# Prologue layer-norm: inverse standard deviation moved from ScalarE to GpSimd, tiles re-split between VectorE and ScalarE, first adjacency loads issued later

A Trainium2 kernel in raw Bass, reviewed for correctness before it was run.

## The reference

~~~python
import numpy as np
import jax
import jax.numpy as jnp
def _softmax(x, axis=-1):
    return jax.nn.softmax(x, axis=axis)
def _gelu(x):
    return jax.nn.gelu(x, approximate=True)
def _silu(x):
    return jax.nn.silu(x)
def _sigmoid(x):
    return jax.nn.sigmoid(x)
def _layernorm(x, axis=-1, eps=1e-05):
    m = jnp.mean(x, axis=axis, keepdims=True)
    v = jnp.var(x, axis=axis, keepdims=True)
    return (x - m) / jnp.sqrt(v + eps)
def _scatter_add(tgt, idx, src, axis=0):
    return tgt.at[idx].add(src)
def _segment_sum(src, seg, n):
    return jax.ops.segment_sum(src, seg, n)
kernel_name = 'mk_adj_preln_d2_adj_r2_1492f6'
def setup_inputs(seed: int=0):
    np.random.seed(seed)
    _w = jnp.asarray
    def _rec_inputs():
        import jax
        import jax.numpy as jnp
        _gk = jax.random.key(seed)
        x = -0.0005207 + 1.001 * jax.random.normal(jax.random.fold_in(_gk, 1), (8192, 128), jnp.float32)
        _a = jax.random.bernoulli(jax.random.fold_in(_gk, 2), 0.000244141, (8192, 8192))
        _a = jnp.logical_or(_a, jnp.swapaxes(_a, -1, -2))
        _a = jnp.logical_or(_a, jnp.eye(8192, dtype=bool))
        _af = _a.astype(jnp.float32)
        adj = _af
        return (x, adj)
    x, adj = _rec_inputs()
    def _L0_gnn_setup():
        import jax, jax.numpy as jnp
        import numpy as np
        NEG_INF = -9000000000000000.0
        ALPHA = 0.2
        key = jax.random.key(seed)
        ks = jax.random.split(key, 8)
        N, F = (4096, 128)
        h = jax.random.normal(ks[0], (N, F), dtype=jnp.float32)
        adj = jax.random.randint(ks[1], (N, N), 0, 2).astype(jnp.float32)
        W = jax.random.normal(ks[2], (F, F), dtype=jnp.float32) * 0.05
        a = jax.random.normal(ks[3], (2 * F, 1), dtype=jnp.float32) * 0.05
        w_ih = jax.random.normal(ks[4], (3 * F, F), dtype=jnp.float32) * 0.05
        w_hh = jax.random.normal(ks[5], (3 * F, F), dtype=jnp.float32) * 0.05
        b_ih = jax.random.normal(ks[6], (3 * F,), dtype=jnp.float32) * 0.05
        b_hh = jax.random.normal(ks[7], (3 * F,), dtype=jnp.float32) * 0.05
        return {'h': h, 'adj': adj, 'W': W, 'a': a, 'w_ih': w_ih, 'w_hh': w_hh, 'b_ih': b_ih, 'b_hh': b_hh}
    _L0_gnn_all = _L0_gnn_setup()
    _L0_gnn_in = {k: v for k, v in _L0_gnn_all.items() if k in ('W', 'a', 'w_ih', 'w_hh', 'b_ih', 'b_hh')}
    del _L0_gnn_all
    def _L1_gnn_setup():
        import jax, jax.numpy as jnp
        import numpy as np
        N_NODES = 8192
        D_FEAT = 128
        key = jax.random.key(seed)
        k1, k2, k3 = jax.random.split(key, 3)
        x = jax.random.normal(k1, (N_NODES, D_FEAT), dtype=jnp.float32)
        adj_matrix = jax.random.uniform(k2, (N_NODES, N_NODES), dtype=jnp.float32) / N_NODES
        W = jax.random.normal(k3, (D_FEAT, D_FEAT), dtype=jnp.float32) / np.sqrt(D_FEAT)
        b = jnp.zeros((D_FEAT,), dtype=jnp.float32)
        return {'x': x, 'adj_matrix': adj_matrix, 'W': W, 'b': b}
    _L1_gnn_all = _L1_gnn_setup()
    _L1_gnn_in = {k: v for k, v in _L1_gnn_all.items() if k in ('W', 'b')}
    del _L1_gnn_all
    return {'x': x, 'adj': adj, 'L0_gnn_W': _L0_gnn_in['W'], 'L0_gnn_a': _L0_gnn_in['a'], 'L0_gnn_w_ih': _L0_gnn_in['w_ih'], 'L0_gnn_w_hh': _L0_gnn_in['w_hh'], 'L0_gnn_b_ih': _L0_gnn_in['b_ih'], 'L0_gnn_b_hh': _L0_gnn_in['b_hh'], 'L1_gnn_W': _L1_gnn_in['W'], 'L1_gnn_b': _L1_gnn_in['b']}
def reference(x, adj, L0_gnn_W, L0_gnn_a, L0_gnn_w_ih, L0_gnn_w_hh, L0_gnn_b_ih, L0_gnn_b_hh, L1_gnn_W, L1_gnn_b):
    import jax
    import jax.numpy as jnp
    def _L0_gnn_ref(h, adj, W, a, w_ih, w_hh, b_ih, b_hh):
        import jax, jax.numpy as jnp
        import numpy as np
        NEG_INF = -9000000000000000.0
        ALPHA = 0.2
        F_out = W.shape[1]
        Wh = h @ W
        src = Wh @ a[:F_out]
        dst = Wh @ a[F_out:]
        e = jax.nn.leaky_relu(src + dst.T, ALPHA)
        att = jnp.where(adj > 0, e, NEG_INF)
        att = jax.nn.softmax(att, axis=1)
        h_prime = att @ Wh
        gi = h_prime @ w_ih.T + b_ih
        gh = h @ w_hh.T + b_hh
        i_r, i_z, i_n = jnp.split(gi, 3, axis=1)
        h_r, h_z, h_n = jnp.split(gh, 3, axis=1)
        r = jax.nn.sigmoid(i_r + h_r)
        z = jax.nn.sigmoid(i_z + h_z)
        n = jnp.tanh(i_n + r * h_n)
        return (1.0 - z) * n + z * h
    def _L1_gnn_ref(x, adj_matrix, W, b):
        import jax, jax.numpy as jnp
        import numpy as np
        N_NODES = 8192
        D_FEAT = 128
        h = jnp.einsum('nd,ed->ne', x, W) + b
        return jnp.matmul(adj_matrix, h)
    h = jnp.maximum(_layernorm(x, axis=-1), 0.0)
    x = x + _L0_gnn_ref(h, adj, L0_gnn_W, L0_gnn_a, L0_gnn_w_ih, L0_gnn_w_hh, L0_gnn_b_ih, L0_gnn_b_hh)
    h = jnp.maximum(_layernorm(x, axis=-1), 0.0)
    x = x + _L1_gnn_ref(h, adj, L1_gnn_W, L1_gnn_b)
    return x
_drawn_inputs = setup_inputs
def setup_inputs(seed=0):
    import zlib
    import numpy as np
    out = dict(_drawn_inputs(seed))
    spreads = {'L1_gnn_b': (0.0, 0.1)}
    factors = {'L0_gnn_a': 8.0, 'L0_gnn_b_hh': 4.693}
    for name, (base, spread) in spreads.items():
        noise = np.random.default_rng([zlib.crc32(name.encode()), seed]).standard_normal(out[name].shape)
        drawn = base * np.exp(spread * noise) if base else spread * noise
        out[name] = jnp.asarray(drawn.astype(out[name].dtype))
    for name, factor in factors.items():
        out[name] = (out[name] * factor).astype(out[name].dtype)
    return out
~~~

## The kernel before

This version passed the check below.

Parts that the change does not touch are left out, as marked.

~~~python
from contextlib import ExitStack
import concourse.bass as bass
from concourse import mybir
N = 8192
F = 128
P = 128
NT = N // P
CH = 2048
NC = N // CH
GC = 512
NG = N // GC
GPC = CH // GC
NB = 4
LAG = 2
POOLED = (0, 3)
CREDIT = 1
SLOPE = 0.2
NEG = 9000000000000000.0
GSCALE = 128.0
GMOST = 256.0
GLEAST = 2.0 ** -6
LEAST = -3.0e38
EPS = 1e-5
RW = 256
NS = N // RW
JC = 16
CS = NT // JC
TW = F + 1
TC = 2 * TW + 2
TSCALE = 2048.0
MARK = 0.5
SPREAD = 12.0
WNORM = 2.0
STEEP = 2.0 ** 60
GRAIN = 2.0 ** -16
ON_ACT = 8
BY_DVE = 6
f32 = mybir.dt.float32
f16 = mybir.dt.float16
bf16 = mybir.dt.bfloat16
f8 = mybir.dt.float8e4
u32 = mybir.dt.uint32
u8 = mybir.dt.uint8
ALU = mybir.AluOpType
ACT = mybir.ActivationFunctionType
AX = mybir.AxisListType
def graph_layers(nc, xb, adj, adjb, w, wt, a, w_ih, w_hh, wiht, whht, b_ih, b_hh, w1, w1t, b1, out):
    outer = ExitStack()
    with outer:
        def sem(name):
            return outer.enter_context(nc.semaphore(name))
        redo = outer.enter_context(nc.sbuf_tensor("redo", [1, 1], mybir.dt.int32))
        binary_adjacency(nc, sem, redo, xb, adjb, w, wt, a, wiht, whht, b_ih, b_hh, w1t, b1, out)
        needed = nc.values_load(redo[0:1, 0:1], min_val=0, max_val=1)
        with nc.If(needed != 0):
            any_adjacency(nc, outer, xb, adj, w, a, w_ih, w_hh, b_ih, b_hh, w1, b1, out)
def binary_adjacency(nc, sem, redo, xb, adjb, w, wt, a, wiht, whht, b_ih, b_hh, w1t, b1, out):
    ctx = ExitStack()
    with ctx:
        def sb(name, shape, dt=f32):
            return ctx.enter_context(nc.sbuf_tensor(name, shape, dt))
        def ps(name, cols=512):
            return ctx.enter_context(nc.psum_tensor(name, [P, cols], f32))
        TB = sb("TB", [P, NT, 2, TC], f16)
        WG = sb("WG", [P, NT, F + 3])
        X = [sb(f"X{b}", [P, JC * RW]) for b in range(2)]
        M = sb("M", [P, 2 * CS, JC * RW // 4], u32)
        Y = [sb(f"Y{b}", [P, JC * RW // 4], u32) for b in range(2)]
        AE = sb("AE", [P, 4, TC])
        JK = sb("JK", [P, 8 * TW])
        R = sb("R", [P, 8, RW])
        X1, XT, HS, HT = [[R[:, i, :], R[:, j, :]] for i, j in ((0, 1), (5, 2), (6, 3), (7, 4))]
        SB = [sb(f"SB{b}", [P, RW]) for b in range(2)]
# ... lines 74 to 84 left out
        BI = sb("BI", [P, 5 * F], bf16)
# ... lines 86 to 88 left out
        wext = sb("wext", [P, F + 2])
        epst = sb("epst", [P, 1])
        half = sb("half", [P, 2])
        rden = sb("rden", [P, 2])
        st = sb("st", [P, 2, 6])
# ... lines 94 to 106 left out
        bad = sb("bad", [P, 8])
        wsq = sb("wsq", [P, 1])
        verdict = sb("verdict", [1, 1])
        H = M[:, :, :].rearrange("p c k -> p (c k)").bitcast(f32).rearrange("p (t f) -> p t f", f=F)
# ... lines 111 to 113 left out
        GS = WG[:, :, :].rearrange("p t f -> p (t f)")[:, 0:NT * F].bitcast(f16).rearrange("p (t f) -> p t f", f=2 * F)
        PB = [AEf[:, 0:8 * TW].rearrange("p (j f) -> p j f", f=TW),
              JK[:, :].rearrange("p (j f) -> p j f", f=TW)]
        YW = [X[0][:, :].bitcast(u32), X[1][:, :].bitcast(u32)]
        TBf = TB[:, :, :, :].rearrange("p j m c -> p (j m c)")
        YW += [TBf[:, k * 8192:(k + 1) * 8192].bitcast(u32) for k in range(2)]
        YB = [words.bitcast(f8) for words in YW]
        junk = JK[:, 0:JC * RW // 4].bitcast(u8)
        early_junk = R[:, 0:4, :].rearrange("p r k -> p (r k)").bitcast(u8)
        stx = JK[:, 0:NT * 6].rearrange("p (t k) -> p t k", k=6)
        mvx = JK[:, 400:400 + NT * 2].rearrange("p (t k) -> p t k", k=2)
        sdx = JK[:, 530:530 + NT]
        rsx = JK[:, 600:600 + NT]
        nmx = JK[:, 670:670 + NT]
        wtt = X1[0][:, 0:F]
# ... lines 129 to 140 left out
        h_d = nc.dram_tensor("h_rows", [P, NT, F], f32).ap()
        ht_d = nc.dram_tensor("h_columns", [P, N], f32).ap()
        s_d = nc.dram_tensor("s_row", [NT, P], f32).ap()
        y_d = nc.dram_tensor("mask_bytes", [NS, P, CS, JC * RW // 4], u32).ap()
        b_d = nc.dram_tensor("bias_parts", [3, 5, F], bf16).ap()
        x1_d = nc.dram_tensor("x_after_gat", [P, NT, F], f32).ap()
        A = [[ps(f"A{t}{m}") for m in range(2)] for t in range(2)]
        TG = ps("TG")
        GP = ps("GP", 1024)
        GQ = ps("GQ")
        GP3 = GP[:, :].rearrange("p (t f) -> p t f", f=512)
        GQ3 = GQ[:, 0:RW].rearrange("p (t f) -> p t f", f=F)
        WB = [A[0][0], A[0][1], A[1][0], A[1][1]]
        TP = [TG, GQ]
        PH2 = [A[0][0], A[0][1], A[1][0], A[1][1]]
        w_in, b_in, wt_in = sem("w_in"), sem("b_in"), sem("wt_in")
        p_x = [sem(f"p_x{q}") for q in range(8)]
        p_id, p_one, p_bias, p_wa, p_ab = sem("p_id"), sem("p_one"), sem("p_bias"), sem("p_wa"), sem("p_ab")
        p_st, p_mv, p_sd, p_rs, p_nm, p_hd, p_ha = (
            sem(n) for n in ("p_st", "p_mv", "p_sd", "p_rs", "p_nm", "p_hd", "p_ha"))
        p_tr, p_ht, p_wh, p_ev = sem("p_tr"), sem("p_ht"), sem("p_wh"), sem("p_ev")
        p_hout, p_htout, p_sout = sem("p_hout"), [sem(f"p_hto{b}") for b in range(4)], sem("p_sout")
        p_dg, p_sb, p_sbe = sem("p_dg"), sem("p_sb"), sem("p_sbe")
        p_dm, p_dmt, p_k, p_sq, p_exp = (sem(n) for n in ("p_dm", "p_dmt", "p_k", "p_sq", "p_exp"))
        p_nd = sem("p_nd")
        t_p, t_hi, t_lo, t_lop = sem("t_p"), sem("t_hi"), sem("t_lo"), sem("t_lop")
        t_sc = k_w = sem("t_sc")
        c_in = [sem(f"c_in{b}") for b in range(2)]
        c_st = [sem(f"c_st{b}") for b in range(2)]
        c_y, c_cnt, c_ua, c_ud, c_m1, c_m2, c_pe = (
            sem(n) for n in ("c_y", "c_cnt", "c_ua", "c_ud", "c_m1", "c_m2", "c_pe"))
        turn = sem("turn")
        s_in = [sem(f"s_in{b}") for b in range(2)]
        g_in = [sem(f"g_in{b}") for b in range(2)]
        e_t0, e_ev = sem("e_t0"), [sem(f"e_ev{t}") for t in range(2)]
        d_sum, d_n, d_rec, d_hp = sem("d_sum"), sem("d_n"), sem("d_rec"), sem("d_hp")
        g_a, g_1, g_b, g_2, d_rh, d_tmp, g_3 = (sem(n) for n in ("g_a", "g_1", "g_b", "g_2", "d_rh", "d_tmp", "g_3"))
        d_u, d_x1, d_st, d_mv, d_ve, g_rs, d_h2 = (
# ... lines 179 to 206 left out
            return words.bitcast(f8)[:, jj * RW:(jj + 1) * RW]
        with nc.Block() as block:
            @block.sync
            def _(sp):
                for q in range(8):
                    sp.dma_start(H[:, q * 8:(q + 1) * 8, :], xb[:, q * 8:(q + 1) * 8, :]).then_inc(p_x[q], 16)
                for dst, src in ((brow[0:3, :], b_ih.rearrange("(r c) -> r c", c=F)),
                                 (bhid, b_hh[0:2 * F].rearrange("(r c) -> r c", c=F)),
                                 (brow[3:4, :], b_hh[2 * F:3 * F].rearrange("(r c) -> r c", c=F)),
                                 (brow[4:5, :], b1.rearrange("(r c) -> r c", c=F))):
                    sp.dma_start(dst, src).then_inc(b_in, 16)
                sp.wait_ge(p_x[7], 16)
                for k in range(16):
                    sp.wait_ge(p_ht, k + 1)
                    sp.dma_start(ht_d[:, k * 512:(k + 1) * 512], hTq[k % 4]).then_inc(p_htout[k % 4], 16)
                    if k % 2:
                        q = k // 2
                        sp.dma_start(h_d[:, q * 8:(q + 1) * 8, :], H[:, q * 8:(q + 1) * 8, :]).then_inc(p_hout, 16)
                    if k in (3, 7):
                        b = k // 4
                        sp.dma_start(X[b][:, :], adjb[b, :, :]).then_inc(c_in[b], 16)
                    if k == 9:
                        sp.wait_ge(p_bias, 6)
                        for part in range(3):
                            sp.dma_start(b_d[part, :, :], bpart[part]).then_inc(b_in, 16)
                    if k == 13:
                        sp.wait_ge(b_in, 112)
                        sp.wait_ge(p_one, 1)
                        for part in range(3):
                            sp.dma_start(BI[32 * part:32 * part + 1, :],
                                         b_d[part, :, :].rearrange("r c -> (r c)").rearrange("(o n) -> o n", o=1)).then_inc(
                                             b_in, 16)
                sp.wait_ge(p_sq, 3)
                sp.dma_start(s_d, srow).then_inc(p_sout, 16)
                sp.wait_ge(p_sout, 16)
                sp.wait_ge(p_hout, 128)
                for b in range(4):
                    sp.wait_ge(p_htout[b], 64)
                s_all = s_d.rearrange("t p -> (t p)").rearrange("(o n) -> o n", o=1)
                def s_load(g, u):
                    sp.dma_start(SB[u][:, :], s_all[:, bass.ts(g, RW)].to_broadcast([P, RW])).then_inc(s_in[u], 16)
                def x1_store(q, u):
                    sp.wait_ge(d_x1, q + 1)
# ... lines 250 to 297 left out
                        y_load(k * 4 + b, b)
                        sp.wait_ge(q_o, k * 4 + b - 3)
                        x1_load(k * 4 + b - 2, b % 2)
                for t in range(NS - 2, NS):
                    sp.wait_ge(q_o, t - 1)
                    x1_load(t, t % 2)
            @block.gpsimd
            def _(pool):
                nc.gpsimd.memset(ident[:, :], 0.0).then_inc(p_id, 1)
                nc.gpsimd.memset(ones[:, :], 1.0)
                nc.gpsimd.memset(epst[:, :], EPS)
                nc.gpsimd.memset(half[:, :], -0.5)
                nc.gpsimd.memset(onesb[:, :], 1.0)
                nc.gpsimd.memset(BI[:, :], 0.0).then_inc(p_one, 1)
                pool.wait_ge(p_id, 1)
                nc.gpsimd.affine_select(out=ident[:, :], in_=ident[:, :], compare_op=ALU.not_equal, fill=1.0,
                                        base=0, pattern=[[-1, P]], channel_multiplier=1).then_inc(p_id, 1)
                nc.gpsimd.memset(WG[:, :, F + 2:F + 3], 1.0).then_inc(p_one, 1)
                pool.wait_ge(b_in, 64)
                nc.gpsimd.tensor_tensor(brow[0:2, :], brow[0:2, :], bhid, ALU.add).then_inc(p_bias, 1)
                src = [brow] + bres
                for k in range(3):
                    pool.wait_ge(p_bias, 2 * k + 1)
                    nc.gpsimd.tensor_copy(bpart[k], src[k]).then_inc(p_bias, 1)
                    if k < 2:
                        pool.wait_ge(p_bias, 2 * k + 2)
                        nc.gpsimd.tensor_tensor(bres[k], src[k], bpart[k], ALU.subtract).then_inc(p_bias, 1)
                pool.wait_ge(b_in, 112)
                nc.gpsimd.memset(TB[:, :, :, 2 * TW:2 * TW + 2], 1.0).then_inc(p_one, 1)
                for i in range(1, 16, 2):
                    j = i // 2 * 8
                    pool.wait_ge(t_hi, i + 1)
                    nc.gpsimd.tensor_tensor(TB[:, j:j + 8, 1, TW:2 * TW], PB[1], TB[:, j:j + 8, 1, 0:TW],
                                            ALU.subtract).then_inc(t_lop, 1)
                def slot(g, u, k):
                    if in_range(g, 2):
                        q = g - 2
                        pool.wait_ge(d_ve, q + 1)
                        nc.gpsimd.tensor_tensor(rstd[:, :], ve[:, :], half[:, :], ALU.pow).then_inc(g_rs, 1)
                each_row_block(pool, slot)
                for g in range(NS, NS + 2):
                    slot(g, g % 2, g // 2)
            @block.scalar
            def _(act):
                for c in range(2):
                    act.dma_start(acol[:, c:c + 1], a[c * F:(c + 1) * F, :]).then_inc(w_in, 16)
                act.dma_start(wtt, wt).then_inc(w_in, 16)
                act.dma_start(wext[:, 2:F + 2], w).then_inc(w_in, 16)
                act.dma_start(wihT[:, :], wiht).then_inc(wt_in, 16)
                act.dma_start(whhT[:, :], whht).then_inc(wt_in, 16)
                act.dma_start(w1T[:, :], w1t).then_inc(wt_in, 16)
                def column(k):
                    act.wait_ge(p_tr, k + 1)
                    wait(act, p_htout[k % 4], k // 4 * 16)
                    nc.scalar.activation(hTq[k % 4], TP[k % 2][:, :], ACT.Relu).then_inc(p_ht, 1)
                def features(k):
                    for b in range(2):
                        act.wait_ge(p_wh, 2 * k + b + 1)
                        t = k * 4 + b * 2
                        nc.scalar.activation(
                            WG[:, t:t + 2, 0:F + 2],
                            WB[(2 * k + b) % 4][:, 0:2 * (F + 2)].rearrange("p (t f) -> p t f", f=F + 2),
                            ACT.Copy).then_inc(p_ev, 1)
                def deviation(q):
                    act.wait_ge(p_mv, q + 1)
                    nc.scalar.activation(sdx[:, q * 8:(q + 1) * 8],
                                         mvx[:, q * 8:(q + 1) * 8, 1:2].rearrange("p t k -> p (t k)"), ACT.Sqrt,
                                         bias=epst[:, :]).then_inc(p_sd, 1)
                act.wait_ge(p_one, 1)
                deviation(0)
                for q in range(8):
                    if q < 7:
                        deviation(q + 1)
                    act.wait_ge(p_nm, q + 1)
                    for t in range(q * 8 + BY_DVE, q * 8 + 8):
                        ins = nc.scalar.activation(H[:, t, :], H[:, t, :], ACT.Identity, bias=nmx[:, t:t + 1],
                                                   scale=rsx[:, t:t + 1])
                    ins.then_inc(p_ha, 1)
                    if q == 7:
                        nc.scalar.activation(wsq[:, :], epst[:, :], ACT.Exp)
                    column(2 * q)
                    if q > 0:
                        features(2 * q - 1)
                    column(2 * q + 1)
                    features(2 * q)
                features(15)
                act.wait_ge(p_sb, 1)
                nc.scalar.activation(SB[0][:, :], GP[:, 512:512 + RW], ACT.Copy).then_inc(p_sbe, 1)
                act.wait_ge(p_k, 2)
                dcol = WG[:, :, 1:2].rearrange("p t f -> p (t f)")
                nc.scalar.activation(bt[:, :], dcol, ACT.Exp, bias=kt[:, 0:1]).then_inc(p_exp, 1)
                nc.scalar.activation(dt_[:, :], dcol, ACT.Exp, bias=kt[:, 1:2], scale=SLOPE).then_inc(p_exp, 1)
                act.wait_ge(p_sq, 2)
                nc.scalar.activation(ct[:, :], sk, ACT.Exp, scale=SLOPE - 1.0).then_inc(p_exp, 1)
                nc.scalar.activation(wsq[:, :], epst[:, :], ACT.Sigmoid)
                def table_high(i):
                    act.wait_ge(t_p, i + 1)
                    if i == 0:
                        act.wait_ge(p_one, 3)
                    j, m = i // 2 * 8, i % 2
                    nc.scalar.activation(TB[:, j:j + 8, m, 0:TW], PB[i % 2], ACT.Copy).then_inc(t_hi, 1)
                def sign_mask(g, u, k, c):
# ... lines 400 to 407 left out
                    for jj in range(first_on_act(g), JC):
                        j = c * JC + jj
                        ins = nc.scalar.activation(rows(mask1(c), jj), SB[u][:, :], ACT.Sigmoid, scale=STEEP,
                                                   bias=dsteep[:, j:j + 1], saturate=False)
                    ins.then_inc(c_ua, 1)
                def count(g, u, k, c):
# ... lines 414 to 474 left out
                    act.dma_start(out[:, bass.ts(t, 2), :], HS[u].rearrange("p (t f) -> p t f", f=F)).then_inc(
                        q_out[u], 16)
                with act.Fori(0, NS // 2) as k:
                    for u in range(2):
                        store(k * 2 + u, u)
                for u in range(2):
                    act.wait_ge(q_out[u], NS // 2 * 16)
            @block.vector
            def _(dve):
                def stats(q):
                    dve.wait_ge(p_x[q], 16)
                    for t in range(q * 8, q * 8 + 8):
                        ins = nc.vector.bn_stats(stx[:, t, :], H[:, t, :])
                    ins.then_inc(p_st, 1)
                    dve.wait_ge(p_st, q + 1)
                    for t in range(q * 8, q * 8 + 8):
                        ins = nc.vector.bn_aggr(mvx[:, t, :], stx[:, t, :])
                    ins.then_inc(p_mv, 1)
                def normalised(q):
                    dve.wait_ge(p_sd, q + 1)
                    at = slice(q * 8, q * 8 + 8)
                    nc.vector.reciprocal(rsx[:, at], sdx[:, at]).then_inc(p_rs, 1)
                    dve.wait_ge(p_rs, q + 1)
                    nc.vector.scalar_tensor_tensor(nmx[:, at], mvx[:, at, 0:1].rearrange("p t k -> p (t k)"), -1.0,
                                                   rsx[:, at], ALU.mult, ALU.mult).then_inc(p_nm, 1)
                    for t in range(q * 8, q * 8 + BY_DVE):
                        ins = nc.vector.tensor_scalar(H[:, t, :], H[:, t, :], mvx[:, t, 0:1], rsx[:, t:t + 1], ALU.subtract,
                                                      ALU.mult)
                        if t % 4 == 3:
                            ins.then_inc(p_hd, 1)
                    ins.then_inc(p_hd, 1)
                stats(0)
                for q in range(8):
                    if q < 7:
                        stats(q + 1)
                    normalised(q)
                    if q == 0:
                        dve.wait_ge(p_wa, 1)
                        nc.vector.tensor_copy(wext[:, 0:2], GP[:, 0:2]).then_inc(p_ab, 1)
                    if q == 3:
                        dve.wait_ge(p_ev, 1)
# ... lines 516 to 519 left out
                        for t in range(2):
                            ins = nc.vector.tensor_scalar(diag[:, t * P:(t + 1) * P], ident[:, :], sq0[:, t:t + 1], None,
                                                          ALU.mult)
                        ins.then_inc(p_dg, 1)
# ... lines 524 to 539 left out
                dve.wait_ge(p_dm, 1)
                nc.vector.tensor_scalar(dmb, ones[:, :], bad[:, 6:7], None, ALU.mult).then_inc(p_dm, 1)
                nc.vector.tensor_reduce(bad[:, 5:6], dcol, AX.X, ALU.min)
                nc.vector.tensor_scalar(nd[:, :], dcol, -1.0, None, ALU.mult)
                nc.vector.tensor_scalar(dq, dcol, GRAIN, GRAIN, ALU.add, ALU.subtract).then_inc(p_nd, 1)
                dve.wait_ge(p_nd, 1)
                nc.vector.tensor_scalar(dsteep[:, :], dq, STEEP, None, ALU.mult).then_inc(p_nd, 1)
                dve.wait_ge(p_dmt, 2)
                nc.vector.tensor_reduce(kt[:, 2:3], GP[:, 0:P], AX.X, ALU.max).then_inc(p_k, 1)
                dve.wait_ge(p_k, 1)
                nc.vector.tensor_scalar(kt[:, 0:1], kt[:, 2:3], -1.0, None, ALU.mult)
                nc.vector.tensor_scalar(kt[:, 1:2], kt[:, 2:3], -SLOPE, None, ALU.mult).then_inc(p_k, 1)
                nc.vector.tensor_scalar(sk, scol, kt[:, 2:3], 0.0, ALU.add, ALU.max).then_inc(p_sq, 1)
                nc.vector.tensor_copy(srow, GP[0:NT, P:2 * P]).then_inc(p_sq, 1)
                def table_product(i):
                    if i == 0:
                        for n, table in enumerate((bt, dt_)):
                            dve.wait_ge(p_exp, n + 1)
                            nc.vector.tensor_scalar(table[:, :], table[:, :], TSCALE, None, ALU.mult).then_inc(t_sc, 1)
                        dve.wait_ge(p_one, 2)
                        for b in range(2):
                            dve.wait_ge(p_htout[b], 64)
                        dve.wait_ge(t_sc, 2)
                    wait(dve, (t_lo, t_lop)[i % 2], i // 2)
                    j, m = i // 2 * 8, i % 2
                    by = (bt, dt_)[m][:, j:j + 8].rearrange("p (j o) -> p j o", o=1).to_broadcast([P, 8, TW])
                    nc.vector.tensor_tensor(PB[i % 2], WG[:, j:j + 8, 2:F + 3], by, ALU.mult).then_inc(t_p, 1)
                def table_low(i):
# ... lines 568 to 571 left out
                def compare(g, u, k, c):
# ... lines 573 to 580 left out
                    for jj in range(first_on_act(g)):
                        j = c * JC + jj
                        ins = nc.vector.tensor_scalar(rows(mask1(c), jj), SB[u][:, :], nd[:, j:j + 1], None, ALU.is_ge,
                                                      saturate=False)
                    ins.then_inc(c_ud, 1)
# ... lines 586 to 594 left out
                def attended(q):
# ... lines 596 to 608 left out
                    total = nm[:, :, F:F + 1].rearrange("p t f -> p (t f)")
                    nc.vector.reciprocal(rden[:, :], total).then_inc(d_rec, 1)
                    nc.vector.tensor_copy(den[:, bass.ts(q, 2)], total)
                    dve.wait_ge(d_rec, q + 1)
                    for t in range(2):
                        ins = nc.vector.tensor_scalar(hp[:, t * F:(t + 1) * F], nm[:, t, 0:F], rden[:, t:t + 1], None,
                                                      ALU.mult)
                    ins.then_inc(d_hp, 1)
# ... lines 617 to 622 left out
                def updated(q, u, n):
# ... lines 624 to 640 left out
                    ins.then_inc(d_st, 1)
                    dve.wait_ge(p_one, 1)
                    dve.wait_ge(d_st, q + 1)
                    for t in range(2):
                        ins = nc.vector.bn_aggr(mv[:, t, :], st[:, t, :])
                    ins.then_inc(d_mv, 1)
                    dve.wait_ge(d_mv, q + 1)
                    nc.vector.tensor_scalar(ve[:, :], mv[:, :, 1:2].rearrange("p t k -> p (t k)"), EPS, None,
                                            ALU.add).then_inc(d_ve, 1)
                def normed(q, u):
# ... lines 651 to 720 left out
                def judge():
                    dve.wait_ge(k_w, 3)
                    nc.vector.tensor_reduce(bad[:, 3:4], GP[:, 0:NS], AX.X, ALU.max).then_inc(k_v, 1)
                    nc.vector.tensor_reduce(bad[:, 4:5], GP[:, P:2 * P], AX.X, ALU.max).then_inc(k_v, 1)
                    nc.vector.tensor_scalar(bad[:, 7:8], bad[:, 0:1], GMOST * GSCALE, None, ALU.is_le).then_inc(k_v, 1)
                    limits = ((0, GLEAST * GSCALE, ALU.is_ge), (2, 2.0 ** -10, ALU.is_ge), (3, 0.5, ALU.is_le),
                              (4, WNORM, ALU.is_le), (5, SPREAD, ALU.is_le))
                    for n, (at, limit, op) in enumerate(limits):
                        dve.wait_ge(k_v, 10 + n)
                        nc.vector.scalar_tensor_tensor(bad[:, 7:8], bad[:, at:at + 1], limit, bad[:, 7:8], op,
                                                       ALU.mult).then_inc(k_v, 1)
                    dve.wait_ge(k_v, 15)
                    nc.vector.tensor_scalar(bad[:, 7:8], bad[:, 7:8], 0.5, None, ALU.is_lt).then_inc(k_v, 1)
                examine()
                for b in range(4):
# ... lines 736 to 740 left out
                dve.wait_ge(k_all, 1)
                nc.vector.tensor_scalar(verdict[:, :], TG[0:1, 0:1], 0.0, None, ALU.not_equal).then_inc(k_say, 1)
                dve.wait_ge(k_say, 1)
                nc.vector.tensor_copy(redo[:, :], verdict[:, :]).then_inc(k_say, 1)
            @block.tensor
            def _(pe):
                pe.wait_ge(w_in, 64)
                nc.tensor.matmul(GP[:, 0:2], wtt, acol, start=True, stop=True).then_inc(p_wa, 1)
                def weighted(k):
                    pe.wait_ge(p_ht, k + 1)
                    for b in range(2):
                        wait(pe, p_ev, 2 * k + b - 3)
                        for d in range(2):
                            at = d * (F + 2)
                            i = (b * 2 + d) * F
                            ins = nc.tensor.matmul(WB[(2 * k + b) % 4][:, at:at + F + 2], hTq[k % 4][:, i:i + F],
                                                   wext[:, :], start=True, stop=True)
                        ins.then_inc(p_wh, 1)
                pe.wait_ge(p_id, 2)
                pe.wait_ge(p_ab, 1)
                for k in range(16):
                    pe.wait_ge(p_hd, k + 1)
                    if k % 2:
                        pe.wait_ge(p_ha, k // 2 + 1)
                    wait(pe, p_ht, k - 1)
                    for t in range(4):
# ... lines 767 to 811 left out
                def projected(q):
                    pe.wait_ge(g_4, q + 1)
                    wait(pe, d_lo, q)
                    for t in range(2):
                        at = GQ[:, t * F:(t + 1) * F]
                        nc.tensor.matmul(at, onesb[:, :], BI[:, 4 * F:5 * F], start=(t == 0), stop=False,
                                         skip_group_check=True)
                        ins = nc.tensor.matmul(at, h2T[:, t * F:(t + 1) * F], w1T[:, :], start=False, stop=(t == 1),
                                               skip_group_check=True)
                    ins.then_inc(g_d, 1)
# ... lines 822 to 831 left out
                def slot(g, u, k):
                    for c in range(CS):
                        if isinstance(g, int) and g == 0:
                            pe.wait_ge(t_lo, 2 * (c + 1))
                            pe.wait_ge(t_lop, 2 * (c + 1))
                            if c == 0:
                                pe.wait_ge(p_one, 3)
                        pe.wait_ge(c_m2, g * CS + c + 1)
                        for t in range(2):
# ... lines 841 to 900 left out
def any_adjacency(nc, outer, xb, adj, w, a, w_ih, w_hh, b_ih, b_hh, w1, b1, out):
# ... lines 902 to 905 left out
    with ctx:
        def sb(name, shape, dt=f32):
            return ctx.enter_context(nc.sbuf_tensor("any_" + name, shape, dt))
        def ps(name):
            return ctx.enter_context(nc.psum_tensor("any_" + name, [P, 512], f32))
        def sem(name):
            return outer.enter_context(nc.semaphore("any_" + name))
        H = sb("H", [P, NT, F])
        WH = sb("WH", [P, NT, F + 2])
        DB = sb("DB", [P, N])
        Z = [sb(f"Z{b}", [P, N]) for b in range(2)]
        PT = [sb(f"PT{b}", [P, GC]) for b in range(NB)]
# ... lines 918 to 928 left out
        bsum = Z[1][0:1, 7 * F:9 * F]
        bias = sb("bias", [P, 4 * F])
        b1b = sb("b1b", [P, F])
        epst = sb("epst", [P, 1])
# ... lines 933 to 956 left out
        x1_dram = nc.dram_tensor("x_after_layer_0", [N, F], f32)
        x1_t = x1_dram.ap().rearrange("(t p) f -> t p f", p=P)
        TP = [ps(f"TP{b}") for b in range(NB)]
        TG = ps("TG")
        GP = ps("GP")
        OP = ps("OP")
        OQ = ps("OQ")
        ACC = [OP, OQ]
        s_in, s_id, s_tr, s_cp, s_v = (sem(n) for n in ("w_in", "w_id", "w_tr", "w_cp", "w_v"))
        with nc.Block() as block:
# ... lines 967 to 980 left out
            @block.gpsimd
            def _(pool):
                nc.gpsimd.memset(ident[:, :], 0.0).then_inc(s_id, 1)
                nc.gpsimd.memset(ones[:, :], 1.0).then_inc(s_id, 1)
                nc.gpsimd.memset(epst[:, :], EPS).then_inc(s_id, 1)
                nc.gpsimd.memset(half[:, :], -0.5).then_inc(s_id, 1)
                pool.wait_ge(s_id, 4)
                nc.gpsimd.affine_select(out=ident[:, :], in_=ident[:, :], compare_op=ALU.not_equal, fill=1.0,
                                        base=0, pattern=[[-1, P]], channel_multiplier=1).then_inc(s_id, 1)
# ... lines 990 to 1007 left out
            def _(dve):
# ... lines 1009 to 1017 left out
                nc.vector.tensor_copy(wext[:, F:F + 2], TG[:, 0:2]).then_inc(s_v, 1)
                nc.vector.tensor_copy(wab[:, :], TG[:, 1:2].to_broadcast([P, P])).then_inc(s_v, 1)
                dve.wait_ge(s_tr, 3)
                nc.vector.tensor_copy(bias[:, :], GP[:, :]).then_inc(s_v, 1)
                nc.vector.tensor_copy(b1b[:, :], OP[:, 0:F]).then_inc(s_v, 1)
        n_dve, n_std, n_hs, n_tr, n_hT, n_mm, n_wh, n_db = (
            sem(n) for n in ("n_dve", "n_std", "n_hs", "n_tr", "n_hT", "n_mm", "n_wh", "n_db"))
        B = 4
# ... lines 1026 to 1031 left out
        with nc.Block() as block:
            @block.vector
            def _(dve):
                dve.sem_inc(n_dve, CREDIT)
                with dve.Fori(0, NT // B) as k:
# ... lines 1037 to 1041 left out
                    dve.wait_ge(n_std, k + 1)
                    nc.vector.reciprocal(rsb, sdb).then_inc(n_dve, 1)
                    dve.wait_ge(n_dve, CREDIT + k * 6 + 5)
                    dve.wait_ge(n_tr, CREDIT + k)
# ... lines 1046 to 1049 left out
                    dve.wait_ge(n_dve, CREDIT + k * 6 + 6)
                    nc.vector.tensor_scalar(hb, hb, 0.0, None, ALU.max).then_inc(n_hs, 1)
                    dve.wait_ge(n_hs, k + 1)
                    nc.vector.tensor_scalar(H[:, bass.ts(k, B), :].rearrange("p b f -> p (b f)"), hb, 1.0, None,
# ... lines 1054 to 1061 left out
            def _(act):
                act.sem_inc(n_hT, CREDIT)
                with act.Fori(0, NT // B) as k:
                    act.wait_ge(n_dve, CREDIT + k * 6 + 4)
                    nc.scalar.activation(sdb, mvb[:, :, 1:2].rearrange("p b k -> p (b k)"), ACT.Sqrt,
                                         bias=epst[:, :]).then_inc(n_std, 1)
                    act.wait_ge(n_tr, CREDIT + k + 1)
                    act.wait_ge(n_mm, CREDIT + k)
# ... lines 1070 to 1106 left out
        KM, KV, KA, KP, KQ = 3, 13, 4, 4, 4
# ... lines 1108 to 1118 left out
        with nc.Block() as block:
# ... lines 1120 to 1140 left out
            def _(dve):
# ... lines 1142 to 1158 left out
                def shift(e):
# ... lines 1160 to 1162 left out
                    dve.wait_ge(a_max, e * KM + 2)
                    nc.vector.tensor_scalar(nm[:, :], nm[:, :], -1.0, None, ALU.mult).then_inc(a_max, 1)
                def leaky(e, u, c):
                    dve.wait_ge(a_x, e * NC + c + 1)
# ... lines 1167 to 1209 left out
                ORDER = ["v0", "root", "v1", "late", "g0", "v2", "l0", "g1", "v3", "max", "l1", "shift", "g2", "l2", "l3",
# ... lines 1211 to 1235 left out
            def _(pool):
                def step(g):
                    def done(ins):
                        ins.then_inc(g_q, 1)
                    pool.wait_ge(g_a, g * KA + 3)
                    done(nc.gpsimd.tensor_tensor(xp[:, :], hs[:, :], nn[:, :], ALU.subtract))
                    pool.wait_ge(g_q, g * KQ + 1)
                    done(nc.gpsimd.tensor_tensor(xp[:, :], xp[:, :], rz[:, F:2 * F], ALU.mult))
                    pool.wait_ge(g_q, g * KQ + 2)
                    done(nc.gpsimd.tensor_tensor(xp[:, :], xp[:, :], nn[:, :], ALU.add))
                    pool.wait_ge(g_q, g * KQ + 3)
                    pool.wait_ge(x_in, (g + 1) * 16)
                    wait(pool, x_out, g * 16)
                    done(nc.gpsimd.tensor_tensor(x1s[:, :], xp[:, :], xt[:, :], ALU.add))
                    pool.wait_ge(g_v, g * KV + 10)
                    nc.gpsimd.tensor_tensor(rstd[:, :], ve[:, :], half[:, :], ALU.pow).then_inc(g_r, 1)
                def mask(e, u, m, c):
                    pool.wait_ge(a_in[u][c], (m + 1) * 16)
                    nc.gpsimd.tensor_tensor(step_p[:, u * NC + c:u * NC + c + 1], half[:, :], half[:, :], ALU.add)
                    z = Z[u][:, c * CH:(c + 1) * CH]
                    nc.gpsimd.tensor_scalar(z, z, 0.0, -NEG, ALU.is_le, ALU.mult).then_inc(a_k, 1)
                def slot(T, u, n):
                    for what in ORDER:
# ... lines 1259 to 1263 left out
                ORDER = ["k0", "g", "k3"]
# ... lines 1265 to 1267 left out
            def _(act):
                def add(e, u, c):
                    act.wait_ge(a_v, e * NC + c + 1)
                    z = Z[u][:, c * CH:(c + 1) * CH]
                    nc.scalar.activation(z, z, ACT.Identity, bias=scol[:, :]).then_inc(a_x, 1)
                def add_max(e):
                    act.wait_ge(a_max, e * KM + 1)
                    nc.scalar.activation(mxs[:, :], mx[:, :], ACT.Identity, bias=scol[:, :]).then_inc(a_ms, 1)
                def exp(e, u, c):
                    act.wait_ge(a_l, e * NC + c + 1)
                    if c == 0:
                        act.wait_ge(a_max, (e + 1) * KM)
                    z = Z[u][:, c * CH:(c + 1) * CH]
                    nc.scalar.activation(z, z, ACT.Exp, bias=nm[:, :], accum_out=rs[u][:, c:c + 1]).then_inc(a_p, 1)
                def copy(T, c):
                    act.wait_ge(a_tr, T * NG + c + 1)
# ... lines 1284 to 1298 left out
                PLAN = {0: ["f2"], 1: ["late"], 2: ["f3"], 4: ["g0", "x0"], 5: ["x1"], 7: ["x2"], 8: ["g1"], 10: ["m", "x3"],
# ... lines 1300 to 1324 left out
            def _(pe):
# ... lines 1326 to 1360 left out
                PLAN = {0: (2, 2), 2: (2, 3), 4: (1, 0), 6: (1, 1)}
# ... lines 1362 to 1387 left out
        OB = [OP, GP]
        with nc.Block() as block:
# ... lines 1390 to 1439 left out
            @block.gpsimd
            def _(pool):
                def slot(T, u, n):
                    pool.wait_ge(l_o, T + 1)
                    pool.dma_start(out_t[T, :, :], ot[u]).then_inc(l_out[u], 16)
                pairs(pool, slot)
                for b in range(2):
                    pool.wait_ge(l_out[b], NT // 2 * 16)
_INS = ['xb', 'adj', 'adjb', 'L0_gnn_W', 'L0_gnn_WT', 'L0_gnn_a', 'L0_gnn_w_ih', 'L0_gnn_w_hh', 'L0_gnn_w_ihT', 'L0_gnn_w_hhT',
        'L0_gnn_b_ih', 'L0_gnn_b_hh', 'L1_gnn_W', 'L1_gnn_WT', 'L1_gnn_b']
_OUTS = [((P, NT, F), 'float32')]
def kernel(**inputs):
# ... lines 1452 to 1462 left out
    for name in _INS:
        arr = _np.ascontiguousarray(laid[name])
        arrays[f"in_{name}_dram"] = arr
        args.append(nc.dram_tensor(f"in_{name}_dram", arr.shape, _mybir.dt.from_np(arr.dtype),
                                   kind="ExternalInput").ap())
    for i, (shape, dtype) in enumerate(_OUTS):
        dt = _mybir.dt.from_np(_np.dtype(dtype))
        args.append(nc.dram_tensor(f"out_{i}_dram", shape, dt, kind="ExternalOutput").ap())
# ... lines 1471 to 1474 left out
~~~

## The change

The first layer norm no longer uses a ScalarE square root followed by a VectorE reciprocal. VectorE adds EPS to the variance and GpSimd raises the sum to the power -0.5, so ScalarE can load its Exp table at the start. ScalarE's freed time is spent on a third tile of every eight (`BY_DVE = 5`). The first two adjacency blocks are queued later, so that they do not compete with the prologue's DMAs.

~~~diff
--- before.py
+++ after.py
@@ -33,9 +33,9 @@
 WNORM = 2.0
 STEEP = 2.0 ** 60
 GRAIN = 2.0 ** -16
 ON_ACT = 8
-BY_DVE = 6
+BY_DVE = 5
 f32 = mybir.dt.float32
 f16 = mybir.dt.float16
 bf16 = mybir.dt.bfloat16
 f8 = mybir.dt.float8e4
@@ -155,10 +155,10 @@
         PH2 = [A[0][0], A[0][1], A[1][0], A[1][1]]
         w_in, b_in, wt_in = sem("w_in"), sem("b_in"), sem("wt_in")
         p_x = [sem(f"p_x{q}") for q in range(8)]
         p_id, p_one, p_bias, p_wa, p_ab = sem("p_id"), sem("p_one"), sem("p_bias"), sem("p_wa"), sem("p_ab")
-        p_st, p_mv, p_sd, p_rs, p_nm, p_hd, p_ha = (
-            sem(n) for n in ("p_st", "p_mv", "p_sd", "p_rs", "p_nm", "p_hd", "p_ha"))
+        p_st, p_mv, p_sd, p_nm, p_hd, p_ha = (
+            sem(n) for n in ("p_st", "p_mv", "p_sd", "p_nm", "p_hd", "p_ha"))
         p_tr, p_ht, p_wh, p_ev = sem("p_tr"), sem("p_ht"), sem("p_wh"), sem("p_ev")
         p_hout, p_htout, p_sout = sem("p_hout"), [sem(f"p_hto{b}") for b in range(4)], sem("p_sout")
         p_dg, p_sb, p_sbe = sem("p_dg"), sem("p_sb"), sem("p_sbe")
         p_dm, p_dmt, p_k, p_sq, p_exp = (sem(n) for n in ("p_dm", "p_dmt", "p_k", "p_sq", "p_exp"))
@@ -221,10 +221,10 @@
                     sp.dma_start(ht_d[:, k * 512:(k + 1) * 512], hTq[k % 4]).then_inc(p_htout[k % 4], 16)
                     if k % 2:
                         q = k // 2
                         sp.dma_start(h_d[:, q * 8:(q + 1) * 8, :], H[:, q * 8:(q + 1) * 8, :]).then_inc(p_hout, 16)
-                    if k in (3, 7):
-                        b = k // 4
+                    if k in (11, 15):
+                        b = k // 4 - 2
                         sp.dma_start(X[b][:, :], adjb[b, :, :]).then_inc(c_in[b], 16)
                     if k == 9:
                         sp.wait_ge(p_bias, 6)
                         for part in range(3):
@@ -312,8 +312,16 @@
                 pool.wait_ge(p_id, 1)
                 nc.gpsimd.affine_select(out=ident[:, :], in_=ident[:, :], compare_op=ALU.not_equal, fill=1.0,
                                         base=0, pattern=[[-1, P]], channel_multiplier=1).then_inc(p_id, 1)
                 nc.gpsimd.memset(WG[:, :, F + 2:F + 3], 1.0).then_inc(p_one, 1)
+                pool.wait_ge(p_one, 1)
+                def deviation(q):
+                    pool.wait_ge(p_sd, 2 * q + 1)
+                    at = slice(q * 8, q * 8 + 8)
+                    nc.gpsimd.tensor_tensor(rsx[:, at], sdx[:, at], half[:, 0:1].to_broadcast([P, 8]), ALU.pow).then_inc(
+                        p_sd, 1)
+                for q in range(4):
+                    deviation(q)
                 pool.wait_ge(b_in, 64)
                 nc.gpsimd.tensor_tensor(brow[0:2, :], brow[0:2, :], bhid, ALU.add).then_inc(p_bias, 1)
                 src = [brow] + bres
                 for k in range(3):
@@ -321,8 +329,10 @@
                     nc.gpsimd.tensor_copy(bpart[k], src[k]).then_inc(p_bias, 1)
                     if k < 2:
                         pool.wait_ge(p_bias, 2 * k + 2)
                         nc.gpsimd.tensor_tensor(bres[k], src[k], bpart[k], ALU.subtract).then_inc(p_bias, 1)
+                for q in range(4, 8):
+                    deviation(q)
                 pool.wait_ge(b_in, 112)
                 nc.gpsimd.memset(TB[:, :, :, 2 * TW:2 * TW + 2], 1.0).then_inc(p_one, 1)
                 for i in range(1, 16, 2):
                     j = i // 2 * 8
@@ -357,25 +367,16 @@
                         nc.scalar.activation(
                             WG[:, t:t + 2, 0:F + 2],
                             WB[(2 * k + b) % 4][:, 0:2 * (F + 2)].rearrange("p (t f) -> p t f", f=F + 2),
                             ACT.Copy).then_inc(p_ev, 1)
-                def deviation(q):
-                    act.wait_ge(p_mv, q + 1)
-                    nc.scalar.activation(sdx[:, q * 8:(q + 1) * 8],
-                                         mvx[:, q * 8:(q + 1) * 8, 1:2].rearrange("p t k -> p (t k)"), ACT.Sqrt,
-                                         bias=epst[:, :]).then_inc(p_sd, 1)
                 act.wait_ge(p_one, 1)
-                deviation(0)
+                nc.scalar.activation(wsq[:, :], epst[:, :], ACT.Exp)
                 for q in range(8):
-                    if q < 7:
-                        deviation(q + 1)
                     act.wait_ge(p_nm, q + 1)
                     for t in range(q * 8 + BY_DVE, q * 8 + 8):
                         ins = nc.scalar.activation(H[:, t, :], H[:, t, :], ACT.Identity, bias=nmx[:, t:t + 1],
                                                    scale=rsx[:, t:t + 1])
                     ins.then_inc(p_ha, 1)
-                    if q == 7:
-                        nc.scalar.activation(wsq[:, :], epst[:, :], ACT.Exp)
                     column(2 * q)
                     if q > 0:
                         features(2 * q - 1)
                     column(2 * q + 1)
@@ -489,13 +490,15 @@
                     dve.wait_ge(p_st, q + 1)
                     for t in range(q * 8, q * 8 + 8):
                         ins = nc.vector.bn_aggr(mvx[:, t, :], stx[:, t, :])
                     ins.then_inc(p_mv, 1)
+                    dve.wait_ge(p_mv, q + 1)
+                    nc.vector.tensor_scalar(sdx[:, q * 8:(q + 1) * 8],
+                                            mvx[:, q * 8:(q + 1) * 8, 1:2].rearrange("p t k -> p (t k)"), EPS, None,
+                                            ALU.add).then_inc(p_sd, 1)
                 def normalised(q):
-                    dve.wait_ge(p_sd, q + 1)
+                    dve.wait_ge(p_sd, 2 * q + 2)
                     at = slice(q * 8, q * 8 + 8)
-                    nc.vector.reciprocal(rsx[:, at], sdx[:, at]).then_inc(p_rs, 1)
-                    dve.wait_ge(p_rs, q + 1)
                     nc.vector.scalar_tensor_tensor(nmx[:, at], mvx[:, at, 0:1].rearrange("p t k -> p (t k)"), -1.0,
                                                    rsx[:, at], ALU.mult, ALU.mult).then_inc(p_nm, 1)
                     for t in range(q * 8, q * 8 + BY_DVE):
                         ins = nc.vector.tensor_scalar(H[:, t, :], H[:, t, :], mvx[:, t, 0:1], rsx[:, t:t + 1], ALU.subtract,
~~~

## The check

The check is the build for the chip, then a run in the instruction-level simulator with its race detector on. The run must end, and the outputs must be finite and agree with the reference within bounds. The ways it can end:

A. it passes
B. a data race: two accesses to the same memory (SBUF, PSUM or DRAM) that nothing orders, a PSUM bank conflict among them
C. a semaphore race: a wait that different increments can meet, or an increment or clear that is not ordered with a wait and can change what the wait sees
D. deadlock or hang: instructions wait on each other for ever, whether the build finds the cycle, the simulator stops, or the run times out
E. NaN or inf turns up in an output or on the way
F. wrong values: finite, but they differ from the reference by more than the check allows
G. a read of memory that was never written or still holds another tile's data, or an access out of bounds
H. the build refuses the kernel: no space, an operand or instruction that the hardware rules do not allow, or a check of the builder such as low-precision accumulation
I. the chip stops the program with an error

## The review, before the run

**Least trusted: `p_sd`, which two engines now increment.** VectorE adds one at the end of each `stats(q)`, when `sdx` is ready. GpSimd adds one in each `deviation(q)`, when `rsx` is ready. The waits are `pool.wait_ge(p_sd, 2 * q + 1)` and `dve.wait_ge(p_sd, 2 * q + 2)`. These numbers fit a strict alternation of VectorE, GpSimd, VectorE, GpSimd.

VectorE does not run in that order. It calls `stats(0)`, and then in each trip `if q < 7: stats(q + 1)` before `normalised(q)`. When it reaches the wait in `normalised(q)` it has already issued q+2 increments of its own.

- q=0: the wait is for 2. `stats(0)` and `stats(1)` supply 2 with none from GpSimd.
- q=1: the wait is for 4. VectorE supplies 3, so one GpSimd increment, that of `deviation(0)`, is enough.
- q=6: the wait is for 14. VectorE supplies 8, so six from GpSimd are enough, and `deviation(6)` is the seventh.
- q=7: no further stats call, so 8 + 8 = 16 and the wait is exact.

For q = 0 to 6 the wait can be met either by GpSimd's increment for this q or by VectorE's look-ahead increment. Nothing orders those two. `deviation(0)` needs only `stats(0)`, so it runs concurrently with `stats(1)`. The value needed was 2q+3 for q<7 and 16 for q=7, or a semaphore for each producer.

The wait guards `rsx[:, at]`. GpSimd writes it; VectorE reads it in `scalar_tensor_tensor` and `tensor_scalar`. ScalarE reads it as `scale=rsx[:, t:t + 1]` after `p_nm`, so its ordering is inherited from the same weak wait. No other line orders the write before these reads.

In simulated time GpSimd's eight-element pow probably ends before `stats(1)`, with its seventeen compute instructions, does. The values may therefore come out right. A detector that asks which increments can satisfy a wait should report it anyway, at the wait and before the `rsx` access.

**Checked and found safe**
- GpSimd's wait: it has itself made q increments, so 2q+1 requires q+1 from VectorE, which implies that `stats(q)` is done.
- `sdx`: `dve.wait_ge(p_mv, q + 1)` stands between `bn_aggr` and the EPS add. The Trainium skill's VectorE page says that program order alone does not make such a read-after-write safe. Slices for different q are disjoint.
- `half` on GpSimd: `pool.wait_ge(p_one, 1)` follows the BI memset, which comes after the `half` memset on the same engine. The broadcast to `[P, 8]` matches the other operands, and `ALU.pow` on GpSimd is already used for `rstd`.
- `BY_DVE = 5`: `p_hd` still rises twice per q, at t%4==3 and at the fifth tile. ScalarE takes tiles 5 to 7, and PE waits on `p_ha` for odd k. Every tile is covered once.
- Adjacency loads: k=11 gives b=0 and k=15 gives b=1. Each is issued once, with one increment of 16 on `c_in[b]`, as before.
- Deadlock: SP's `p_bias` wait at k=9 needs only deviations 0 to 3 and `b_in` at 64. VectorE's `p_ev` wait at q=3 needs the first column, which does not depend on that SP wait. Deviations 4 to 7 come after the bias work, whose inputs are already queued. No cycle was found.
- JK layout: `sdx` 530–593, `rsx` 600–663 and `nmx` 670–733 do not overlap. The exact wait at q=7 proves all GpSimd work on JK finished before VectorE writes `PB[1]`.
- Numerics: (var + EPS)^-0.5 equals the old reciprocal of the square root, and its input is positive.
- The early Exp into `wsq` reads `epst` after `p_one`. Moving it ahead only separates it further from later uses.

Chances: A 8%, B 14%, C 72%, D 1%, E 1%, F 2%, G 1%, H 1%, I 0%.

Forecast: C

## The result

The version failed with a semaphore race.

~~~text
SemaphoreRace: DVE (I-1406) waits for semaphore $118 p_sd >= 2, which can be met by Pool (I-509) (incremented it to 2) and also by DVE (I-1404) (incremented it to 3): on hardware the wait may pass after either.
~~~

## The repair

A later version passed the same check. Against the failing version:

~~~diff
--- before.py
+++ after.py
@@ -150,20 +150,20 @@
         GQ = ps("GQ")
         GP3 = GP[:, :].rearrange("p (t f) -> p t f", f=512)
         GQ3 = GQ[:, 0:RW].rearrange("p (t f) -> p t f", f=F)
         WB = [A[0][0], A[0][1], A[1][0], A[1][1]]
         TP = [TG, GQ]
         PH2 = [A[0][0], A[0][1], A[1][0], A[1][1]]
         w_in, b_in, wt_in = sem("w_in"), sem("b_in"), sem("wt_in")
         p_x = [sem(f"p_x{q}") for q in range(8)]
         p_id, p_one, p_bias, p_wa, p_ab = sem("p_id"), sem("p_one"), sem("p_bias"), sem("p_wa"), sem("p_ab")
-        p_st, p_mv, p_sd, p_nm, p_hd, p_ha = (
-            sem(n) for n in ("p_st", "p_mv", "p_sd", "p_nm", "p_hd", "p_ha"))
+        p_st, p_mv, p_sd, p_rs, p_nm, p_hd, p_ha = (
+            sem(n) for n in ("p_st", "p_mv", "p_sd", "p_rs", "p_nm", "p_hd", "p_ha"))
         p_tr, p_ht, p_wh, p_ev = sem("p_tr"), sem("p_ht"), sem("p_wh"), sem("p_ev")
         p_hout, p_htout, p_sout = sem("p_hout"), [sem(f"p_hto{b}") for b in range(4)], sem("p_sout")
         p_dg, p_sb, p_sbe = sem("p_dg"), sem("p_sb"), sem("p_sbe")
         p_dm, p_dmt, p_k, p_sq, p_exp = (sem(n) for n in ("p_dm", "p_dmt", "p_k", "p_sq", "p_exp"))
         p_nd = sem("p_nd")
         t_p, t_hi, t_lo, t_lop = sem("t_p"), sem("t_hi"), sem("t_lo"), sem("t_lop")
         t_sc = k_w = sem("t_sc")
         c_in = [sem(f"c_in{b}") for b in range(2)]
         c_st = [sem(f"c_st{b}") for b in range(2)]
@@ -309,22 +309,22 @@
                 nc.gpsimd.memset(half[:, :], -0.5)
                 nc.gpsimd.memset(onesb[:, :], 1.0)
                 nc.gpsimd.memset(BI[:, :], 0.0).then_inc(p_one, 1)
                 pool.wait_ge(p_id, 1)
                 nc.gpsimd.affine_select(out=ident[:, :], in_=ident[:, :], compare_op=ALU.not_equal, fill=1.0,
                                         base=0, pattern=[[-1, P]], channel_multiplier=1).then_inc(p_id, 1)
                 nc.gpsimd.memset(WG[:, :, F + 2:F + 3], 1.0).then_inc(p_one, 1)
                 pool.wait_ge(p_one, 1)
                 def deviation(q):
-                    pool.wait_ge(p_sd, 2 * q + 1)
+                    pool.wait_ge(p_sd, q + 1)
                     at = slice(q * 8, q * 8 + 8)
                     nc.gpsimd.tensor_tensor(rsx[:, at], sdx[:, at], half[:, 0:1].to_broadcast([P, 8]), ALU.pow).then_inc(
-                        p_sd, 1)
+                        p_rs, 1)
                 for q in range(4):
                     deviation(q)
                 pool.wait_ge(b_in, 64)
                 nc.gpsimd.tensor_tensor(brow[0:2, :], brow[0:2, :], bhid, ALU.add).then_inc(p_bias, 1)
                 src = [brow] + bres
                 for k in range(3):
                     pool.wait_ge(p_bias, 2 * k + 1)
                     nc.gpsimd.tensor_copy(bpart[k], src[k]).then_inc(p_bias, 1)
                     if k < 2:
@@ -490,19 +490,19 @@
                     dve.wait_ge(p_st, q + 1)
                     for t in range(q * 8, q * 8 + 8):
                         ins = nc.vector.bn_aggr(mvx[:, t, :], stx[:, t, :])
                     ins.then_inc(p_mv, 1)
                     dve.wait_ge(p_mv, q + 1)
                     nc.vector.tensor_scalar(sdx[:, q * 8:(q + 1) * 8],
                                             mvx[:, q * 8:(q + 1) * 8, 1:2].rearrange("p t k -> p (t k)"), EPS, None,
                                             ALU.add).then_inc(p_sd, 1)
                 def normalised(q):
-                    dve.wait_ge(p_sd, 2 * q + 2)
+                    dve.wait_ge(p_rs, q + 1)
                     at = slice(q * 8, q * 8 + 8)
                     nc.vector.scalar_tensor_tensor(nmx[:, at], mvx[:, at, 0:1].rearrange("p t k -> p (t k)"), -1.0,
                                                    rsx[:, at], ALU.mult, ALU.mult).then_inc(p_nm, 1)
                     for t in range(q * 8, q * 8 + BY_DVE):
                         ins = nc.vector.tensor_scalar(H[:, t, :], H[:, t, :], mvx[:, t, 0:1], rsx[:, t:t + 1], ALU.subtract,
                                                       ALU.mult)
                         if t % 4 == 3:
                             ins.then_inc(p_hd, 1)
                     ins.then_inc(p_hd, 1)
~~~

## Which parts matter

Each of these was run through the same check:

- only the part of the repair at lines 159 to 160 (from `p_st, p_mv, p_sd, p_nm, p_hd, p_ha = (`) of the failing version: failed with a semaphore race, as before
- the repair without its part at lines 318 to 321 (from `pool.wait_ge(p_sd, 2 * q + 1)`) of the failing version: deadlocked ("DeadlockException: Deadlock detected! / simulate(): machine quiescent with 41 timeline(s) still parked — deadlock: /   core 0 I-1406: parked on SemWait { wait: SyncWait { sync_type: semaphore, id: 119, ant_name: Some("p_rs"), wait_mode: sem_ge_imm, wait_value: Some(1), wait_reg: None }, receive_overhead_ns: 7 }")
- the repair without its part at lines 499 to 499 (from `dve.wait_ge(p_sd, 2 * q + 2)`) of the failing version: failed with a data race ("RaceCondition: Single-core race (core 0) / READ(JK) without proper synchronization with prior op WRITE(JK) which is Pool instruction #14, but this READ is only synchronized with Pool instructions through #4. / Prior Instruction I-509 :  PL TensorTensor wait:S[p_sd]>=1 out=[dt.float32@JK_set+600:[[1032, 128], [1, 8]]] in=[dt.float32@JK_set+530:[[1032, 128], [1, 8]], dt.float32@half_set:[[2, 128], [0, 8]]] op=AluOpType.pow  update:S[p_rs]++1")

## Why

The fault is the counting of `p_sd`, which the change gave two producers. VectorE increments it once at the end of each `stats(q)`, when `sdx` is written. GpSimd increments it once in each `deviation(q)`, when `rsx` is written. The consumer's line `dve.wait_ge(p_sd, 2 * q + 2)` assumes that the two strictly alternate.

VectorE does not alternate. Its code runs `stats(0)`, then in each trip `stats(q + 1)` before `normalised(q)`, for q below 7. At the wait in `normalised(q)` it has itself made q+2 increments, so only q from GpSimd are needed to reach 2q+2. The one that matters, from `deviation(q)`, is the (q+1)th. Only at q=7, where no stats call runs ahead, is the sum exact: 8 + 8 = 16.

The message is the trip q=0, the only one that waits for 2. `stats(0)` makes `p_sd` 1. In the simulated run Pool (I-509) took it to 2 and DVE (I-1404) took it to 3. I-1404 is the look-ahead increment of `stats(1)`. Neither of these two increments needs the other: `stats(1)` does not wait on `p_sd`, and `deviation(0)` waits only for `p_sd` at 1. In the other order `stats(1)` makes the 2 and the wait passes with the pow unfinished.

The wait guards VectorE's reads of `rsx`, directly in `scalar_tensor_tensor` and `tensor_scalar`. ScalarE's `scale=rsx[:, t:t + 1]` follows through `p_nm`.

The repair gives each producer its own semaphore. `p_sd` is now incremented by VectorE alone, and `pool.wait_ge(p_sd, q + 1)` means that `stats(q)` is done. `p_rs` is incremented by GpSimd alone, and `dve.wait_ge(p_rs, q + 1)` means that `deviation(q)` is done. That cures the ordering as well as the report.

The runs of parts agree:

- Declaring `p_rs` alone leaves the same semaphore race.
- Without the GpSimd part, nothing increments `p_rs`. In code order VectorE's `normalised(0)` comes before `stats(2)`. VectorE parks at `p_rs` >= 1 (I-1406 in the tool text) for an increment that no line makes. By the counts, GpSimd should then stop at `deviation(2)`, which wants `p_sd` at 5 while `stats(2)` lies behind VectorE's parked wait. The tool text shown does not list that engine.
- Without the VectorE part, `p_sd` has one producer and no semaphore race is reported. VectorE reaches 2 by itself, and the tool reports a data race on `JK` at offset 600 against I-509, the `rsx` slice of q=0. In this mix the pow no longer increments `p_sd` at all. The run shows that at q=0 VectorE's own increments meet the old value, and that no other line orders the pow before its readers.

So the GpSimd and VectorE parts are needed together, and both name `p_rs`, which the first part declares. `BY_DVE = 5`, the later adjacency loads, the early `Exp` and the pow's operands are the same in the failing version and in the later version that passed, so they are not the fault.

GpSimd's old wait `2 * q + 1` was sufficient by count, since GpSimd had made q of the increments itself. Only one report of the failing version is shown, so the evidence does not settle whether the checker would also have objected to that wait. Waiting for 2q+3 for q below 7 would supply the missing count, but whether the checker accepts it is not run.

## On a chip

It could do harm: the wait can pass before GpSimd's pow is done, and VectorE and then ScalarE would scale rows with whatever `rsx` held. This rests on the code's counts and on the Trainium skill's architecture overview, which says that engines run in parallel and synchronise only through semaphores; no chip run is shown. The exposure looks greatest at q=4, where the wait needs only deviations 0 to 3 from GpSimd, while `deviation(4)` sits behind the bias work and `pool.wait_ge(b_in, 64)`.

## The review in hindsight

The review forecast C and found the line, the engines and the first trip. The deciding step was to count each producer's increments separately at the moment of the wait: "When it reaches the wait in `normalised(q)` it has already issued q+2 increments of its own." It then took q=0, "`stats(0)` and `stats(1)` supply 2 with none from GpSimd", which is the wait for 2 that the tool named.

It also guessed that the pow would end before `stats(1)` in simulated time, and did not let that clear the wait. The tool's values, 2 by Pool and 3 by DVE, agree with that order.

One point was not put to the test. It offered 2q+3 on the shared semaphore as an alternative to "a semaphore for each producer". Both give a sufficient count, but only the second was run, and a shared semaphore leaves either engine able to make the last increment.

## What to carry to other kernels

When a change makes a second engine increment a semaphore, write down for each wait how many increments each producer can have made by then, look-ahead calls of a software pipeline included. If the threshold can be reached without the one increment that the reader needs, the wait does not order that reader, even when the simulated order happens to be right. Here one semaphore for each of the two compute engines made each count mean one thing, but the increment and the wait must move together: moving only the wait deadlocked here, and moving only the increment left a data race.
